# A change to a kernel

A Trainium2 kernel in Tile for eight cores. Each change is traced through the code before it is run; then its result is given, and at the end why.

## The inputs

From the reference program:

~~~python
kernel_name = 'mk_flamingo_gated_d1_seqx_r4_f0c29f'
~~~

The reference program's inputs, by name, type and shape, before any split over the cores:

~~~text
x: bfloat16 [64, 128, 512]
ctx_2048: bfloat16 [64, 128, 512]
g_xattn: bfloat16 [1]
g_ffn: bfloat16 [1]
L0_xattn_Wh: bfloat16 [4, 128, 128]
L0_xattn_wg_w: bfloat16 [512, 512]
L0_xattn_wo_w: bfloat16 [512, 512]
L0_xattn_gn_gamma: bfloat16 [512]
L0_xattn_gn_beta: bfloat16 [512]
L0_ffn_gate_w: bfloat16 [1408, 512]
L0_ffn_up_w: bfloat16 [1408, 512]
L0_ffn_down_w: bfloat16 [512, 1408]
L0_ffn_gate_s: bfloat16 [1408]
L0_ffn_up_s: bfloat16 [1408]
L0_ffn_down_s: bfloat16 [512]
~~~

## The kernel

This version passes the check below.

~~~python
import contextlib
import numpy as np
import ml_dtypes
from concourse import mybir
BF = mybir.dt.bfloat16
F32 = mybir.dt.float32
ALU = mybir.AluOpType
ACT = mybir.ActivationFunctionType
G8 = [list(range(8))]
NB = 8
H = 4
NJ = 11
FS = 704
def input_shard_spec():
    r = ("core_a", "core_b", "hbm")
    return {
        "x": (r, None, None),
        "ctx_2048": (r, None, None),
        "L0_ffn_gate_w": (r, None),
        "L0_ffn_up_w": (r, None),
        "L0_ffn_down_w": (r, None),
        "L0_ffn_gate_s": (r,),
        "L0_ffn_up_s": (r,),
        "L0_ffn_down_s": (r,),
    }
def _decay_T():
    gam = 1.0 - 2.0 ** (-5.0 - np.arange(H, dtype=np.float64))
    idx = np.arange(128, dtype=np.float64)
    expo = idx[None, :] - idx[:, None]
    d = np.where(expo[None] <= 0, gam[:, None, None] ** np.minimum(expo[None], 0.0), 0.0)
    dn = d / np.sqrt(d.sum(axis=-1))[:, None, :]
    dn = dn / np.sqrt(128.0)
    return np.ascontiguousarray(dn.transpose(2, 0, 1).reshape(128, H * 128)).astype(np.float32)
LAT = 0.3
class Buf:
    def __init__(self, pool, make):
        self.pool, self.make, self.t = pool, make, None
        self.users = 0
    def __call__(self):
        if self.t is None:
            self.t = self.make()
        return self.t
class Plan:
    def __init__(self):
        self.ops, self.writers, self.free = [], {}, {}
    def pool(self, name, n):
        self.free[name] = n
    def add(self, eng, dur, fn, r=(), w=(), prio=0.0, bufs=(), lag=0.0):
        deps = set()
        for t in r:
            deps.update(self.writers.get(t, ()))
        i = len(self.ops)
        for t in w:
            self.writers.setdefault(t, []).append(i)
        for b in bufs:
            b.users += 1
        self.ops.append((eng, dur, fn, sorted(deps), prio, list(bufs), lag))
        return i
    def emit(self):
        n = len(self.ops)
        finish, owned, left = {}, set(), {}
        for op in self.ops:
            for b in op[5]:
                left[b] = b.users
        waiting = set(range(n))
        busy, running, order, t = {}, [], [], 0.0
        releases = []
        while waiting or running:
            for e in [e for e in running if e[0] <= t + 1e-9]:
                running.remove(e)
                for b in self.ops[e[1]][5]:
                    left[b] -= 1
                    if left[b] == 0:
                        releases.append((t + LAT, b.pool))
            for x in [x for x in releases if x[0] <= t + 1e-9]:
                releases.remove(x)
                self.free[x[1]] += 1
            nxt = [e[0] for e in running] + [x[0] for x in releases]
            ready = []
            for i in waiting:
                eng, dur, fn, deps, prio, bufs, lag = self.ops[i]
                at, ok = 0.0, True
                for d in deps:
                    if d not in finish:
                        ok = False
                        break
                    f = finish[d] + (0.02 if self.ops[d][0] == eng else LAT)
                    at = max(at, f)
                if not ok:
                    continue
                if at > t + 1e-9:
                    nxt.append(at)
                    continue
                ready.append((prio, i))
            ready.sort()
            for prio, i in ready:
                eng, dur, fn, deps, _, bufs, lag = self.ops[i]
                if busy.get(eng, 0.0) > t + 1e-9:
                    nxt.append(busy[eng])
                    continue
                need = {}
                for b in bufs:
                    if b not in owned:
                        need[b.pool] = need.get(b.pool, 0) + 1
                if any(self.free[p] < c for p, c in need.items()):
                    continue
                for b in bufs:
                    if b not in owned:
                        owned.add(b)
                        self.free[b.pool] -= 1
                busy[eng] = t + dur
                finish[i] = t + dur + lag
                running.append((t + dur + lag, i))
                nxt += [t + dur, t + dur + lag]
                waiting.discard(i)
                order.append(i)
            nxt = [x for x in nxt if x > t + 1e-9]
            if not nxt:
                assert not waiting, "no progress"
                break
            t = min(nxt)
        self.times = (finish, order)
        for i in order:
            self.ops[i][2]()
def kernel(tc, ins, outs):
    nc = tc.nc
    out = outs[0]
    pe, dve, act, pool_e = nc.tensor, nc.vector, nc.scalar, nc.gpsimd
    ET = mybir.EngineType
    pl = Plan()
    add = pl.add
    ident_d = nc.inline_tensor(np.eye(128, dtype=np.float32).astype(ml_dtypes.bfloat16), name="ident_c")
    decay_d = nc.inline_tensor(_decay_T(), name="decay_c")
    with tc.sbuf_pool(name="sb", bufs=1) as P, tc.sbuf_pool(name="wk", bufs=2) as WK, \
            tc.psum_pool(name="psa", bufs=4) as PS, tc.psum_pool(name="psf", bufs=4) as PSF, \
            contextlib.ExitStack() as stack:
        pl.pool("ps", 4)
        pl.pool("pf", 4)
        def ps_buf(dt=F32):
            return Buf("ps", lambda: PS.tile([128, 512 if dt == F32 else 1024], dt, name="ps", tag="ps"))
        def pf_buf(dt=F32):
            return Buf("pf", lambda: PSF.tile([128, 512 if dt == F32 else 1024], dt, name="pf", tag="pf"))
        def wk_buf(shape, dt, tag, bufs):
            pl.free.setdefault(tag, bufs)
            return Buf(tag, lambda: WK.tile(shape, dt, name=tag, tag=tag, bufs=bufs))
        ident = P.tile([128, 128], BF, name="ident")
        X = P.tile([128, NB, 512], BF, name="X")
        C = P.tile([128, NB, 512], BF, name="C", tag="cv")
        wh = P.tile([128, H, 128], BF, name="wh")
        x_in, c_in = ins["x"], ins["ctx_2048"]
        nload = [0]
        def load(dst, src, kb, tok):
            nload[0] += 1
            add("SP", 0.06 + kb / 330.0, lambda: nc.sync.dma_start(out=dst, in_=src), w=[tok], prio=nload[0], lag=2.0)
        load(X[:, 0, :], x_in[0], 131, ("X", 0))
        load(C[:, 0, :], c_in[0], 131, ("C", 0))
        load(ident[:], ident_d[:, :], 33, "ident")
        load(wh[:], ins["L0_xattn_Wh"].rearrange("h d e -> d h e"), 131, "wh")
        for b in range(1, NB):
            load(X[:, b, :], x_in[b], 131, ("X", b))
            load(C[:, b, :], c_in[b], 131, ("C", b))
        decay = P.tile([128, H * 128], F32, name="decay")
        wg = P.tile([128, 4, 512], BF, name="wg")
        wo = P.tile([128, 4, 512], BF, name="wo")
        gw, uw, dw = ins["L0_ffn_gate_w"], ins["L0_ffn_up_w"], ins["L0_ffn_down_w"]
        gn = P.tile([128, 2, 512], BF, name="gn")
        un = P.tile([128, 2, 512], BF, name="un")
        dn = P.tile([64, 1408], BF, name="dn")
        gsc = P.tile([128, 2], BF, name="gsc")
        usc = P.tile([128, 2], BF, name="usc")
        dsc = P.tile([64, 1], BF, name="dsc")
        load(decay[:], decay_d[:, :], 262, "decay")
        for w, (src, t, s, ts) in enumerate(((gw, gn, ins["L0_ffn_gate_s"], gsc), (uw, un, ins["L0_ffn_up_s"], usc))):
            load(t[:, 0, :], src[0:128, :], 131, ("wn", w))
            load(t[:48, 1, :], src[128:176, :], 50, ("wn", w))
            load(ts[:, 0:1], s[0:128].unsqueeze(1), 5, ("wn", w))
            load(ts[:48, 1:2], s[128:176].unsqueeze(1), 5, ("wn", w))
            if w == 0:
                load(wg[:], ins["L0_xattn_wg_w"].rearrange("(k p) e -> p k e", p=128), 524, "wg")
        load(dn[:], dw[:, :], 180, ("wn", 2))
        load(dsc[:], ins["L0_ffn_down_s"][0:64].unsqueeze(1), 5, ("wn", 2))
        gb = P.tile([8, 128], BF, name="gb")
        load(gb[0:4, :], ins["L0_xattn_gn_gamma"].rearrange("(k p) -> k p", p=128), 5, "gb")
        load(gb[4:8, :], ins["L0_xattn_gn_beta"].rearrange("(k p) -> k p", p=128), 5, "gb")
        tg0 = P.tile([128, 2], BF, name="tg0")
        load(tg0[:, 0:1], ins["g_xattn"][:].partition_broadcast(128), 5, "tg0")
        load(tg0[:, 1:2], ins["g_ffn"][:].partition_broadcast(128), 5, "tg0")
        load(wo[:], ins["L0_xattn_wo_w"].rearrange("(k p) e -> p k e", p=128), 524, "wo")
        nhalf = P.tile([128, 8], F32, name="nhalf")
        warm = P.tile([128, 1], F32, name="warm")
        tg = P.tile([128, 2], F32, name="tg")
        add("POOL", 0.1, lambda: pool_e.memset(nhalf[:], -0.5), w=["nhalf"], prio=-100)
        add("ACT", 1.5, lambda: act.activation(warm[:], nhalf[:, 0:1], ACT.Silu), r=["nhalf"], prio=-100)
        recv = P.tile([128, 8, 64], BF, name="recv")
        AT = P.tile([128, H * 128], BF, name="AT")
        walls = [P.tile([128, 8, FS], BF, name="wall%d" % w) for w in range(3)]
        part = P.tile([128, H * 128], BF, name="part")
        stack.enter_context(tc.manual_schedule(engines={ET.PE, ET.DVE, ET.Activation, ET.Pool, ET.SP}))
        ccs = contextlib.ExitStack()
        cc0 = ccs.enter_context(tc.collective(
            replica_groups=G8, shared_outs=[recv[:], AT[:]] + [w[:] for w in walls], sems=5))
        def copy(eng, dst, src):
            return act.copy(dst, src) if eng == "ACT" else dve.tensor_copy(dst, src)
        whT = P.tile([128, H, 128], BF, name="whT")
        G = P.tile([128, H, 128], BF, name="G")
        tpw, gps = ps_buf(BF), ps_buf()
        def f():
            for h in range(H):
                pe.transpose(tpw()[:, h * 128:(h + 1) * 128], wh[:, h, :], ident[:])
        add("PE", 0.5, f, r=["wh", "ident"], w=["tpw"], prio=-50, bufs=[tpw])
        add("ACT", 0.5, lambda: act.copy(whT[:].rearrange("p h d -> p (h d)"), tpw()[:, 0:512]), r=["tpw"], w=["whT"], prio=-50, bufs=[tpw])
        def f():
            for h in range(H):
                pe.matmul(gps()[:, h * 128:(h + 1) * 128], whT[:, h, :], whT[:, h, :], start=True, stop=True)
        add("PE", 0.5, f, r=["whT"], w=["gps"], prio=-50, bufs=[gps])
        add("ACT", 0.5, lambda: act.copy(G[:].rearrange("p h d -> p (h d)"), gps()[:]), r=["gps"], w=["G"], prio=-50, bufs=[gps])
        def ln_ops(key, src, toks, eps, prio, bufs=()):
            mv = P.tile([128, 2], F32, name="mv_%s_%d" % key)
            rr = P.tile([128, 1], F32, name="rr_%s_%d" % key)
            def f():
                st = WK.tile([128, 6], F32, name="st", tag="st", bufs=2)
                vv = WK.tile([128, 1], F32, name="vv", tag="vv", bufs=3)
                dve.bn_stats(st[:], src())
                dve.bn_aggr(mv[:], st[:])
                dve.tensor_scalar(vv[:], mv[:, 1:2], eps, None, op0=ALU.add)
                hold[key] = vv
            add("DVE", 0.85, f, r=toks, w=[("mv",) + key], prio=prio, bufs=bufs)
            add("POOL", 0.6, lambda: pool_e.tensor_tensor(rr[:], hold[key][:], nhalf[:, 0:1], ALU.pow),
                r=[("mv",) + key, "nhalf"], w=[("rr",) + key], prio=prio)
            return mv, rr
        hold = {}
        xnT = P.tile([128, 4, NB, 128], BF, name="xnT")
        kT = P.tile([128, 4, NB, 128], BF, name="kT")
        kgT = P.tile([128, NB, H, 128], BF, name="kgT", tag="xg")
        sc = pf_buf()
        V = None
        sb_V = {}
        def get_V():
            if "V" not in sb_V:
                sb_V["V"] = P.tile([128, NB, 512], BF, name="V", tag="cv")
            return sb_V["V"]
        WT = P.tile([128, 4, NB * 128], BF, name="WT")
        for b in range(NB):
            def cchain(b=b):
                tpc, pkg = ps_buf(BF), ps_buf()
                def f():
                    for k in range(4):
                        pe.transpose(tpc()[:, k * 128:(k + 1) * 128], C[:, b, k * 128:(k + 1) * 128], ident[:])
                add("PE", 0.25, f, r=[("C", b), "ident"], w=[("tpc", b), "Cdone"], prio=b, bufs=[tpc])
                add("ACT", 0.48, lambda: act.copy(kT[:, :, b, :], tpc()[:, 0:512].rearrange("p (k s) -> p k s", k=4)),
                    r=[("tpc", b)], w=[("kT", b)], prio=b, bufs=[tpc])
                def f():
                    for h in range(H):
                        pe.matmul(pkg()[:, h * 128:(h + 1) * 128], G[:, h, :], kT[:, h, b, :], start=True, stop=True)
                add("PE", 0.25, f, r=[("kT", b), "G"], w=[("pkg", b)], prio=b, bufs=[pkg])
                add("ACT", 0.5, lambda: act.copy(kgT[:, b].rearrange("p h s -> p (h s)"), pkg()[:]),
                    r=[("pkg", b)], w=[("kgT", b)], prio=b, bufs=[pkg])
            def xchain(b=b):
                mv, rr = ln_ops(("l1", b), lambda: X[:, b, :], [("X", b)], 1e-5, b)
                xn, tpx = wk_buf([128, 512], BF, "xn", 2), ps_buf(BF)
                add("DVE", 0.33, lambda: dve.tensor_scalar(xn()[:], X[:, b, :], mv[:, 0:1], rr[:], op0=ALU.subtract, op1=ALU.mult),
                    r=[("rr", "l1", b)], w=[("xn", b)], prio=b - 0.5, bufs=[xn])
                def f():
                    for k in range(4):
                        pe.transpose(tpx()[:, k * 128:(k + 1) * 128], xn()[:, k * 128:(k + 1) * 128], ident[:])
                add("PE", 0.25, f, r=[("xn", b), "ident"], w=[("tpx", b)], prio=b - 0.5, bufs=[xn, tpx])
                add("DVE", 0.32, lambda: dve.tensor_copy(xnT[:, :, b, :], tpx()[:, 0:512].rearrange("p (k s) -> p k s", k=4)),
                    r=[("tpx", b)], w=[("xnT", b)], prio=b - 0.5, bufs=[tpx])
                def f():
                    for h in range(H):
                        pe.matmul(sc()[:, h * 128:(h + 1) * 128], kgT[:, b, h, :], xnT[:, h, b, :],
                                  start=(b == 0 and h == 0), stop=(b == NB - 1), skip_group_check=True)
                add("PE", 0.25, f, r=[("kgT", b), ("xnT", b), "sc"], w=["sc"], prio=b - 0.5, bufs=[sc])
            xchain()
            cchain()
        add("DVE", 0.65, lambda: dve.tensor_tensor(part[:], sc()[:], decay[:], ALU.mult), r=["sc", "decay"], w=["part", "kgdone"], prio=-20, bufs=[sc])
        def bcast(dst, src, sem, **kw):
            n = cc0.remote_dma_broadcast_einops(dst, src, remote_sem=cc0.sems[sem], **kw)
            cc0.wait_inc(cc0.sems[sem], n, acquire=[dst])
        add("POOL", 0.3, lambda: bcast(recv[:], part[:], 0, rearrange="R p (S c) -> S p R c", sizes={"c": 64}),
            r=["part"], w=["recv"], prio=-20, lag=1.1)
        pa = ps_buf()
        Ab = P.tile([128, 64], BF, name="Ab")
        Am = P.tile([128, 64], BF, name="Am")
        def f():
            for r in range(8):
                pe.matmul(pa()[:, 0:64], ident[:], recv[:, r, :], start=(r == 0), stop=(r == 7))
        add("PE", 0.3, f, r=["recv"], w=["pa"], prio=-20, bufs=[pa])
        add("ACT", 0.25, lambda: act.activation(Ab[:], pa()[:, 0:64], ACT.Abs), r=["pa"], w=["Ab"], prio=-20, bufs=[pa])
        add("DVE", 0.1, lambda: dve.tensor_scalar(Am[:], Ab[:], 1.0, None, op0=ALU.max), r=["Ab"], w=["Am"], prio=-20)
        add("POOL", 0.3, lambda: bcast(AT[:].rearrange("p (r c) -> p r c", r=8), Am[:], 1, repeat="R p c -> S p R c"),
            r=["Am"], w=["AT", "ATs"], prio=-20, lag=1.1)
        wst = [P.tile([128, FS], BF, name="wst%d" % w) for w in range(3)]
        dps = P.tile([64, 1408], BF, name="dps")
        net = ["ATs"]
        def share(w, prio):
            def f():
                bcast(walls[w][:], wst[w][:], 2 + w, repeat="R p f -> S p R f")
            prev = "ATs" if w == 0 else ("trig", w - 1)
            add("POOL", 0.3, f, r=[("wst", w), prev], w=[("trig", w)], prio=-19 + 0.1 * w)
            add("NET", 4.4, lambda: None, r=[("trig", w)], w=[("wall", w)], prio=w)
        for w, t, ts in ((0, gn, gsc), (1, un, usc)):
            def prep(w=w, t=t, ts=ts):
                sct, tp = wk_buf([128, 2, 512], BF, "wsc", 2), ps_buf(BF)
                def f():
                    dve.tensor_scalar(sct()[:, 0, :], t[:, 0, :], ts[:, 0:1], None, op0=ALU.mult)
                    dve.tensor_scalar(sct()[:48, 1, :], t[:48, 1, :], ts[:48, 1:2], None, op0=ALU.mult)
                add("DVE", 0.65, f, r=[("wn", w)], w=[("wsc", w)], prio=8.2 + w, bufs=[sct])
                def f():
                    tv = tp()[:, 0:FS].rearrange("p (k c) -> p k c", k=4)
                    for k in range(4):
                        pe.transpose(tv[:, k, 0:128], sct()[:, 0, k * 128:(k + 1) * 128], ident[:])
                        pe.transpose(tv[:, k, 128:176], sct()[:48, 1, k * 128:(k + 1) * 128], ident[:48, :48])
                add("PE", 0.5, f, r=[("wsc", w)], w=[("wtp", w)], prio=8.2 + w, bufs=[sct, tp])
                add("ACT", 0.7, lambda: act.copy(wst[w][:], tp()[:, 0:FS]), r=[("wtp", w)], w=[("wst", w)], prio=8.2 + w, bufs=[tp])
            prep()
            share(w, 0)
        def f():
            dnv = dn[:].rearrange("p (r c) -> p r c", r=8)
            dve.tensor_scalar(dps[:, 0:1024].rearrange("p (r c) -> p r c", r=8), dnv[:, :, 0:128], dsc[:, 0:1], None, op0=ALU.mult)
            dve.tensor_scalar(dps[:, 1024:1408].rearrange("p (r c) -> p r c", r=8), dnv[:, :, 128:176], dsc[:, 0:1], None, op0=ALU.mult)
        add("DVE", 1.0, f, r=[("wn", 2)], w=[("wsc", 2)], prio=10.2)
        tpd = ps_buf(BF)
        def f():
            for j in range(NJ):
                pe.transpose(tpd()[:, j * 64:(j + 1) * 64], dps[:, j * 128:(j + 1) * 128], ident[:64, :64])
        add("PE", 0.6, f, r=[("wsc", 2)], w=[("wtp", 2)], prio=10.2, bufs=[tpd])
        add("ACT", 0.7, lambda: act.copy(wst[2][:], tpd()[:, 0:FS]), r=[("wtp", 2)], w=[("wst", 2)], prio=10.2, bufs=[tpd])
        share(2, 0)
        tpg = ps_buf(BF)
        gbT = P.tile([128, 8], F32, name="gbT")
        add("PE", 0.1, lambda: pe.transpose(tpg()[:, 0:8], gb[:], ident[:8, :8]), r=["gb", "ident"], w=["tpg"], prio=11, bufs=[tpg])
        add("DVE", 0.1, lambda: dve.tensor_copy(gbT[:], tpg()[:, 0:8]), r=["tpg"], w=["gbT"], prio=11, bufs=[tpg])
        add("ACT", 0.25, lambda: act.activation(tg[:], tg0[:], ACT.Tanh), r=["tg0"], w=["tg"], prio=11)
        for b in range(NB):
            def vchain(b=b):
                pv = pf_buf()
                e = "ACT" if b % 2 else "DVE"
                def f():
                    for h in range(H):
                        pe.matmul(pv()[:, h * 128:(h + 1) * 128], kT[:, h, b, :], wh[:, h, :], start=True, stop=True)
                add("PE", 0.25, f, r=[("kT", b), "Cdone"], w=[("pv", b)], prio=8.1 + 0.5 * b, bufs=[pv])
                add(e, 0.6, lambda: copy(e, get_V()[:, b, :], pv()[:]), r=[("pv", b)], w=[("V", b)], prio=8.1 + 0.5 * b, bufs=[pv])
            vchain()
        for q in range(2):
            for e in range(4):
                def wchain(q=q, e=e):
                    pw = pf_buf()
                    def f():
                        for k in range(4):
                            pe.matmul(pw()[:], wg[:, k, e * 128:(e + 1) * 128], xnT[:, k, 4 * q:4 * q + 4, :], start=(k == 0), stop=(k == 3))
                    add("PE", 1.0, f, r=["wg"] + [("xnT", 4 * q + i) for i in range(4)], w=[("pw", q, e)], prio=10 + 4 * q, bufs=[pw])
                    add("ACT", 0.5, lambda: act.activation(WT[:, e, q * 512:(q + 1) * 512], pw()[:], ACT.Relu),
                        r=[("pw", q, e)], w=[("WT", q)], prio=10 + 4 * q, bufs=[pw])
                wchain()
        lf = P.tile([128, 2, 4, 8, 48], BF, name="lf")
        for w in range(2):
            def lchain(w=w):
                def f():
                    dve.tensor_copy(lf[:, w], walls[w][:].rearrange("p r (k c) -> p k r c", k=4)[:, :, :, 128:176])
                add("DVE", 0.9, f, r=[("wall", w)], w=[("lf", w)], prio=18)
            lchain()
        def w_block(w, k, j):
            if j < 8:
                return walls[w][:, j, k * 176:k * 176 + 128]
            q = 128 * (j - 8)
            return lf[:, w, k, :, :].rearrange("p r c -> p (r c)")[:, q:q + 128]
        x1 = P.tile([128, NB, 512], F32, name="x1")
        sb_x = {}
        def get_xn2T():
            if 0 not in sb_x:
                sb_x[0] = P.tile([128, 4, NB, 128], BF, name="xn2T", tag="xg")
            return sb_x[0]
        def attn_tail(b):
            pr = 20 + 10 * b - 15
            if b == 0:
                pr = -10
            po, tp, pw, tp2 = ps_buf(), ps_buf(BF), ps_buf(), ps_buf(BF)
            yn, yT, wy = [wk_buf([128, 512], BF, nm, 2) for nm in ("yn", "yT", "wy")]
            xn = wk_buf([128, 512], BF, "xn", 2)
            nm = P.tile([128, 1], F32, name="nm%d" % b)
            def f():
                for h in range(H):
                    pe.matmul(po()[:, h * 128:(h + 1) * 128], AT[:, h * 128:(h + 1) * 128], get_V()[:, b, h * 128:(h + 1) * 128], start=True, stop=True)
            add("PE", 0.27, f, r=["AT", ("V", b), ("wo_done", b - 2)], w=[("po", b)], prio=pr, bufs=[po])
            mv, rr = ln_ops(("o", b), lambda: po()[:], [("po", b)], 1e-3, pr, bufs=[po])
            add("DVE", 0.08, lambda: dve.scalar_tensor_tensor(nm[:], mv[:, 0:1], -1.0, rr[:], op0=ALU.mult, op1=ALU.mult),
                r=[("rr", "o", b)], w=[("nm", b)], prio=pr)
            add("ACT", 0.66, lambda: act.activation(yn()[:], po()[:], ACT.Identity, bias=nm[:], scale=rr[:]),
                r=[("nm", b)], w=[("yn", b)], prio=pr, bufs=[po, yn])
            def f():
                for k in range(4):
                    pe.transpose(tp()[:, k * 128:(k + 1) * 128], yn()[:, k * 128:(k + 1) * 128], ident[:])
            add("PE", 0.27, f, r=[("yn", b)], w=[("ytp", b)], prio=pr, bufs=[yn, tp])
            def f():
                for k in range(4):
                    act.activation(yT()[:, k * 128:(k + 1) * 128], tp()[:, k * 128:(k + 1) * 128], ACT.Identity,
                                   bias=gbT[:, 4 + k:5 + k], scale=gbT[:, k:k + 1])
            add("ACT", 1.1, f, r=[("ytp", b), "gbT"], w=[("yT", b)], prio=pr, bufs=[tp, yT])
            add("DVE", 0.33, lambda: dve.tensor_tensor(wy()[:].rearrange("p (k s) -> p k s", k=4), yT()[:].rearrange("p (k s) -> p k s", k=4),
                                                     WT[:, :, b * 128:(b + 1) * 128], ALU.mult),
                r=[("yT", b), ("WT", b // 4)], w=[("wy", b)], prio=pr, bufs=[yT, wy])
            def f():
                for k in range(4):
                    pe.matmul(pw()[:], wy()[:, k * 128:(k + 1) * 128], wo[:, k, :], start=(k == 0), stop=(k == 3))
            add("PE", 1.06, f, r=[("wy", b), "wo"], w=[("pwo", b), ("wo_done", b)], prio=pr, bufs=[wy, pw])
            add("DVE", 0.67, lambda: dve.scalar_tensor_tensor(x1[:, b, :], pw()[:], tg[:, 0:1], X[:, b, :], op0=ALU.mult, op1=ALU.add),
                r=[("pwo", b), "tg"], w=[("x1", b)], prio=pr, bufs=[pw])
            mv2, rr2 = ln_ops(("l2", b), lambda: x1[:, b, :], [("x1", b)], 1e-5, pr)
            add("DVE", 0.33, lambda: dve.tensor_scalar(xn()[:], x1[:, b, :], mv2[:, 0:1], rr2[:], op0=ALU.subtract, op1=ALU.mult),
                r=[("rr", "l2", b)], w=[("xn2", b)], prio=pr, bufs=[xn])
            def f():
                for k in range(4):
                    pe.transpose(tp2()[:, k * 128:(k + 1) * 128], xn()[:, k * 128:(k + 1) * 128], ident[:])
            add("PE", 0.27, f, r=[("xn2", b)], w=[("xtp", b)], prio=pr, bufs=[xn, tp2])
            add("DVE", 0.32, lambda: dve.tensor_copy(get_xn2T()[:, :, b, :], tp2()[:, 0:512].rearrange("p (k s) -> p k s", k=4)),
                r=[("xtp", b), "kgdone"], w=[("xn2T", b)], prio=pr, bufs=[tp2])
        def ffn(b):
            pr = 20 + 10 * b
            hd = wk_buf([128, 12, 128], BF, "hd", 3)
            for g in range(6):
                def group(g=g):
                    js = [2 * g, 2 * g + 1] if g < 5 else [10]
                    n = len(js) * 128
                    p = pf_buf()
                    sg = wk_buf([128, 256], BF, "sg", 3)
                    def f():
                        for w in range(2):
                            for i, j in enumerate(js):
                                for k in range(4):
                                    pe.matmul(p()[:, w * 256 + i * 128:w * 256 + (i + 1) * 128], w_block(w, k, j), get_xn2T()[:, k, b, :], start=(k == 0), stop=(k == 3))
                    add("PE", 0.53 * len(js), f, r=[("xn2T", b)] + ([("wall", 0), ("wall", 1)] if g < 4 else [("lf", 0), ("lf", 1)]),
                        w=[("pgu", b, g)], prio=pr + 0.1 * g, bufs=[p, hd])
                    add("ACT", 0.36, lambda: act.activation(sg()[:, 0:n], p()[:, 0:n], ACT.Silu), r=[("pgu", b, g)], w=[("sg", b, g)],
                        prio=pr + 0.1 * g, bufs=[p, sg])
                    add("DVE", 0.34, lambda: dve.tensor_tensor(hd()[:, 2 * g:2 * g + len(js), :].rearrange("p j s -> p (j s)"), p()[:, 256:256 + n], sg()[:, 0:n], ALU.mult),
                        r=[("sg", b, g)], w=[("hd", b)], prio=pr + 0.1 * g, bufs=[p, sg, hd])
                group()
            nh = 2 if b == NB - 1 else 1
            nc_ = 512 // nh
            for c in range(nh):
                def down(c=c):
                    p, ob, rx = pf_buf(), wk_buf([128, 512 // nh], BF, "ob%d" % nh, 2), wk_buf([128, 8, 512 // nh], BF, "rx%d" % nh, 3 if nh == 1 else 2)
                    cs = slice(c * nc_, (c + 1) * nc_)
                    def f():
                        for j in range(NJ):
                            pe.matmul(p()[:, 0:nc_], hd()[:, j, :], walls[2][:, c * 8 // nh:(c + 1) * 8 // nh, j * 64:(j + 1) * 64], start=(j == 0), stop=(j == NJ - 1))
                    add("PE", 2.93 / nh, f, r=[("hd", b), ("wall", 2)], w=[("pd", b, c)], prio=pr + 0.7, bufs=[p, hd])
                    add("DVE", 0.67 / nh, lambda: dve.scalar_tensor_tensor(ob()[:], p()[:, 0:nc_], tg[:, 1:2], x1[:, b, cs], op0=ALU.mult, op1=ALU.add),
                        r=[("pd", b, c)], w=[("ob", b, c)], prio=pr - 5, bufs=[p, ob])
                    def f():
                        with tc.collective(replica_groups=G8, shared_outs=[rx()[:]], sems=1) as cc:
                            n = cc.remote_dma_broadcast_einops(rx()[:], ob()[:], remote_sem=cc.sems[0], repeat="R p f -> S p R f")
                            cc.wait_inc(cc.sems[0], n, acquire=[rx()[:]])
                    add("POOL", 1.0, f, r=[("ob", b, c), ("trig", 2), "closed"], w=[("rx", b, c)], prio=pr, bufs=[ob, rx], lag=3.5 / nh)
                    add("SP", 3.3 / nh, lambda: nc.sync.dma_start(out=ov[b][:, :, cs], in_=rx()[:]), r=[("rx", b, c)], w=[], prio=1000 + b, bufs=[rx], lag=2.0)
                down()
        ov = out[:, :, :].rearrange("(r b) p d -> b p r d", b=NB)
        add("POOL", 0.01, lambda: cc_close(), r=[("trig", 2)], w=["closed"], prio=-10)
        def cc_close():
            ccs.close()
        for b in range(NB):
            attn_tail(b)
            ffn(b)
        pl.emit()
~~~

## The check

Each version is built for the chip and then run in the instruction-level simulator with its race detector on. The run must end, and the outputs must be finite and agree with the reference within bounds. A version can fail by a data race, a semaphore race, a deadlock, NaN or inf, wrong values, a read of memory that it has not written, or a refusal by the build. The simulator fills memory that was never written with NaN and refuses most reads of bytes that still belong to an earlier tile. Tile gives a tile its slot at its first write; tiles of one tag take their slots in the order in which the code first writes them, while other ready work may be reordered; a deadlock over slots is found when the kernel is built.

## Change 1, to the kernel above

~~~diff
--- before.py
+++ after.py
@@ -1,4 +1,5 @@
 import contextlib
+import functools
 import numpy as np
 import ml_dtypes
 from concourse import mybir
@@ -31,7 +32,7 @@
     dn = d / np.sqrt(d.sum(axis=-1))[:, None, :]
     dn = dn / np.sqrt(128.0)
     return np.ascontiguousarray(dn.transpose(2, 0, 1).reshape(128, H * 128)).astype(np.float32)
-LAT = 0.3
+LAT = 0.22
 class Buf:
     def __init__(self, pool, make):
         self.pool, self.make, self.t = pool, make, None
@@ -84,7 +85,7 @@
                     if d not in finish:
                         ok = False
                         break
-                    f = finish[d] + (0.02 if self.ops[d][0] == eng else LAT)
+                    f = finish[d] + ((0.13 if eng == "DVE" else 0.03) if self.ops[d][0] == eng else LAT)
                     at = max(at, f)
                 if not ok:
                     continue
@@ -151,14 +152,23 @@
         nload = [0]
         def load(dst, src, kb, tok):
             nload[0] += 1
-            add("SP", 0.06 + kb / 330.0, lambda: nc.sync.dma_start(out=dst, in_=src), w=[tok], prio=nload[0], lag=2.0)
-        load(X[:, 0, :], x_in[0], 131, ("X", 0))
-        load(C[:, 0, :], c_in[0], 131, ("C", 0))
-        load(ident[:], ident_d[:, :], 33, "ident")
-        load(wh[:], ins["L0_xattn_Wh"].rearrange("h d e -> d h e"), 131, "wh")
-        for b in range(1, NB):
+            add("SP", 0.06 + kb / 330.0, lambda: nc.sync.dma_start(out=dst, in_=src), w=[tok], prio=nload[0], lag=0.9)
+        def load_x(b):
             load(X[:, b, :], x_in[b], 131, ("X", b))
+        def load_c(b):
             load(C[:, b, :], c_in[b], 131, ("C", b))
+        add("SP", 1.1, lambda: None, prio=-1)
+        load_x(0)
+        load_c(0)
+        load(ident[:], ident_d[:, :], 60, "ident")
+        load_x(1)
+        load(wh[:], ins["L0_xattn_Wh"].rearrange("h d e -> d h e"), 240, "wh")
+        load_x(2)
+        load_c(1)
+        for b in range(3, NB):
+            load_x(b)
+            load_c(b - 1)
+        load_c(NB - 1)
         decay = P.tile([128, H * 128], F32, name="decay")
         wg = P.tile([128, 4, 512], BF, name="wg")
         wo = P.tile([128, 4, 512], BF, name="wo")
@@ -166,19 +176,18 @@
         gn = P.tile([128, 2, 512], BF, name="gn")
         un = P.tile([128, 2, 512], BF, name="un")
         dn = P.tile([64, 1408], BF, name="dn")
-        gsc = P.tile([128, 2], BF, name="gsc")
-        usc = P.tile([128, 2], BF, name="usc")
-        dsc = P.tile([64, 1], BF, name="dsc")
+        gsc = P.tile([128, 176], BF, name="gsc")
+        usc = P.tile([128, 176], BF, name="usc")
+        dsc = P.tile([128, 64], BF, name="dsc")
         load(decay[:], decay_d[:, :], 262, "decay")
         for w, (src, t, s, ts) in enumerate(((gw, gn, ins["L0_ffn_gate_s"], gsc), (uw, un, ins["L0_ffn_up_s"], usc))):
             load(t[:, 0, :], src[0:128, :], 131, ("wn", w))
             load(t[:48, 1, :], src[128:176, :], 50, ("wn", w))
-            load(ts[:, 0:1], s[0:128].unsqueeze(1), 5, ("wn", w))
-            load(ts[:48, 1:2], s[128:176].unsqueeze(1), 5, ("wn", w))
+            load(ts[:], s[:].partition_broadcast(128), 60, ("wn", w))
             if w == 0:
                 load(wg[:], ins["L0_xattn_wg_w"].rearrange("(k p) e -> p k e", p=128), 524, "wg")
         load(dn[:], dw[:, :], 180, ("wn", 2))
-        load(dsc[:], ins["L0_ffn_down_s"][0:64].unsqueeze(1), 5, ("wn", 2))
+        load(dsc[:], ins["L0_ffn_down_s"][:].partition_broadcast(128), 30, ("wn", 2))
         gb = P.tile([8, 128], BF, name="gb")
         load(gb[0:4, :], ins["L0_xattn_gn_gamma"].rearrange("(k p) -> k p", p=128), 5, "gb")
         load(gb[4:8, :], ins["L0_xattn_gn_beta"].rearrange("(k p) -> k p", p=128), 5, "gb")
@@ -217,18 +226,12 @@
         def ln_ops(key, src, toks, eps, prio, bufs=()):
             mv = P.tile([128, 2], F32, name="mv_%s_%d" % key)
             rr = P.tile([128, 1], F32, name="rr_%s_%d" % key)
-            def f():
-                st = WK.tile([128, 6], F32, name="st", tag="st", bufs=2)
-                vv = WK.tile([128, 1], F32, name="vv", tag="vv", bufs=3)
-                dve.bn_stats(st[:], src())
-                dve.bn_aggr(mv[:], st[:])
-                dve.tensor_scalar(vv[:], mv[:, 1:2], eps, None, op0=ALU.add)
-                hold[key] = vv
-            add("DVE", 0.85, f, r=toks, w=[("mv",) + key], prio=prio, bufs=bufs)
-            add("POOL", 0.6, lambda: pool_e.tensor_tensor(rr[:], hold[key][:], nhalf[:, 0:1], ALU.pow),
-                r=[("mv",) + key, "nhalf"], w=[("rr",) + key], prio=prio)
+            st = P.tile([128, 6], F32, name="st_%s_%d" % key)
+            add("DVE", 0.6, lambda: dve.bn_stats(st[:], src()), r=toks, w=[("st",) + key], prio=prio, bufs=bufs)
+            add("DVE", 0.075, lambda: dve.bn_aggr(mv[:], st[:]), r=[("st",) + key], w=[("mv",) + key], prio=prio)
+            add("POOL", 0.55, lambda: pool_e.tensor_scalar(rr[:], mv[:, 1:2], eps, -0.5, op0=ALU.add, op1=ALU.pow),
+                r=[("mv",) + key], w=[("rr",) + key], prio=prio)
             return mv, rr
-        hold = {}
         xnT = P.tile([128, 4, NB, 128], BF, name="xnT")
         kT = P.tile([128, 4, NB, 128], BF, name="kT")
         kgT = P.tile([128, NB, H, 128], BF, name="kgT", tag="xg")
@@ -280,52 +283,49 @@
         add("POOL", 0.3, lambda: bcast(recv[:], part[:], 0, rearrange="R p (S c) -> S p R c", sizes={"c": 64}),
             r=["part"], w=["recv"], prio=-20, lag=1.1)
         pa = ps_buf()
-        Ab = P.tile([128, 64], BF, name="Ab")
+        Ab = P.tile([128, 64], F32, name="Ab")
         Am = P.tile([128, 64], BF, name="Am")
         def f():
             for r in range(8):
                 pe.matmul(pa()[:, 0:64], ident[:], recv[:, r, :], start=(r == 0), stop=(r == 7))
         add("PE", 0.3, f, r=["recv"], w=["pa"], prio=-20, bufs=[pa])
-        add("ACT", 0.25, lambda: act.activation(Ab[:], pa()[:, 0:64], ACT.Abs), r=["pa"], w=["Ab"], prio=-20, bufs=[pa])
-        add("DVE", 0.1, lambda: dve.tensor_scalar(Am[:], Ab[:], 1.0, None, op0=ALU.max), r=["Ab"], w=["Am"], prio=-20)
+        def f():
+            dve.tensor_scalar(Ab[:], pa()[:, 0:64], -1.0, 1.0, op0=ALU.mult, op1=ALU.max)
+            dve.tensor_tensor(Am[:], Ab[:], pa()[:, 0:64], ALU.max)
+        add("DVE", 0.35, f, r=["pa"], w=["Am"], prio=-20, bufs=[pa])
         add("POOL", 0.3, lambda: bcast(AT[:].rearrange("p (r c) -> p r c", r=8), Am[:], 1, repeat="R p c -> S p R c"),
             r=["Am"], w=["AT", "ATs"], prio=-20, lag=1.1)
         wst = [P.tile([128, FS], BF, name="wst%d" % w) for w in range(3)]
-        dps = P.tile([64, 1408], BF, name="dps")
-        net = ["ATs"]
         def share(w, prio):
             def f():
                 bcast(walls[w][:], wst[w][:], 2 + w, repeat="R p f -> S p R f")
             prev = "ATs" if w == 0 else ("trig", w - 1)
             add("POOL", 0.3, f, r=[("wst", w), prev], w=[("trig", w)], prio=-19 + 0.1 * w)
-            add("NET", 4.4, lambda: None, r=[("trig", w)], w=[("wall", w)], prio=w)
+            add("NET", 4.0, lambda: None, r=[("trig", w)], w=[("wall", w)], prio=w, lag=0.6)
         for w, t, ts in ((0, gn, gsc), (1, un, usc)):
             def prep(w=w, t=t, ts=ts):
-                sct, tp = wk_buf([128, 2, 512], BF, "wsc", 2), ps_buf(BF)
-                def f():
-                    dve.tensor_scalar(sct()[:, 0, :], t[:, 0, :], ts[:, 0:1], None, op0=ALU.mult)
-                    dve.tensor_scalar(sct()[:48, 1, :], t[:48, 1, :], ts[:48, 1:2], None, op0=ALU.mult)
-                add("DVE", 0.65, f, r=[("wn", w)], w=[("wsc", w)], prio=8.2 + w, bufs=[sct])
+                tp = ps_buf(BF)
                 def f():
                     tv = tp()[:, 0:FS].rearrange("p (k c) -> p k c", k=4)
                     for k in range(4):
-                        pe.transpose(tv[:, k, 0:128], sct()[:, 0, k * 128:(k + 1) * 128], ident[:])
-                        pe.transpose(tv[:, k, 128:176], sct()[:48, 1, k * 128:(k + 1) * 128], ident[:48, :48])
-                add("PE", 0.5, f, r=[("wsc", w)], w=[("wtp", w)], prio=8.2 + w, bufs=[sct, tp])
-                add("ACT", 0.7, lambda: act.copy(wst[w][:], tp()[:, 0:FS]), r=[("wtp", w)], w=[("wst", w)], prio=8.2 + w, bufs=[tp])
+                        pe.transpose(tv[:, k, 0:128], t[:, 0, k * 128:(k + 1) * 128], ident[:])
+                        pe.transpose(tv[:, k, 128:176], t[:48, 1, k * 128:(k + 1) * 128], ident[:48, :48])
+                add("PE", 0.5, f, r=[("wn", w)], w=[("wtp", w)], prio=8.2 + w, bufs=[tp])
+                add("DVE", 0.65, lambda: dve.tensor_tensor(wst[w][:].rearrange("p (k c) -> p k c", k=4), tp()[:, 0:FS].rearrange("p (k c) -> p k c", k=4),
+                                                           ts[:].unsqueeze(1).to_broadcast([128, 4, 176]), ALU.mult),
+                    r=[("wtp", w)], w=[("wst", w)], prio=8.2 + w, bufs=[tp])
             prep()
             share(w, 0)
-        def f():
-            dnv = dn[:].rearrange("p (r c) -> p r c", r=8)
-            dve.tensor_scalar(dps[:, 0:1024].rearrange("p (r c) -> p r c", r=8), dnv[:, :, 0:128], dsc[:, 0:1], None, op0=ALU.mult)
-            dve.tensor_scalar(dps[:, 1024:1408].rearrange("p (r c) -> p r c", r=8), dnv[:, :, 128:176], dsc[:, 0:1], None, op0=ALU.mult)
-        add("DVE", 1.0, f, r=[("wn", 2)], w=[("wsc", 2)], prio=10.2)
         tpd = ps_buf(BF)
+        dnv = dn[:].rearrange("p (r c) -> p r c", r=8)
         def f():
             for j in range(NJ):
-                pe.transpose(tpd()[:, j * 64:(j + 1) * 64], dps[:, j * 128:(j + 1) * 128], ident[:64, :64])
-        add("PE", 0.6, f, r=[("wsc", 2)], w=[("wtp", 2)], prio=10.2, bufs=[tpd])
-        add("ACT", 0.7, lambda: act.copy(wst[2][:], tpd()[:, 0:FS]), r=[("wtp", 2)], w=[("wst", 2)], prio=10.2, bufs=[tpd])
+                cols = dnv[:, j, 0:128] if j < 8 else dnv[:, :, 16 * j:16 * j + 16]
+                pe.transpose(tpd()[:, j * 64:(j + 1) * 64], cols, ident[:64, :64])
+        add("PE", 0.6, f, r=[("wn", 2)], w=[("wtp", 2)], prio=10.2, bufs=[tpd])
+        add("DVE", 0.65, lambda: dve.tensor_tensor(wst[2][:].rearrange("p (j c) -> p j c", j=NJ), tpd()[:, 0:FS].rearrange("p (j c) -> p j c", j=NJ),
+                                                   dsc[:].unsqueeze(1).to_broadcast([128, NJ, 64]), ALU.mult),
+            r=[("wtp", 2)], w=[("wst", 2)], prio=10.2, bufs=[tpd])
         share(2, 0)
         tpg = ps_buf(BF)
         gbT = P.tile([128, 8], F32, name="gbT")
@@ -335,7 +335,7 @@
         for b in range(NB):
             def vchain(b=b):
                 pv = pf_buf()
-                e = "ACT" if b % 2 else "DVE"
+                e = "ACT"
                 def f():
                     for h in range(H):
                         pe.matmul(pv()[:, h * 128:(h + 1) * 128], kT[:, h, b, :], wh[:, h, :], start=True, stop=True)
@@ -346,25 +346,18 @@
             for e in range(4):
                 def wchain(q=q, e=e):
                     pw = pf_buf()
-                    def f():
-                        for k in range(4):
+                    def f(k0):
+                        for k in (k0, k0 + 1):
                             pe.matmul(pw()[:], wg[:, k, e * 128:(e + 1) * 128], xnT[:, k, 4 * q:4 * q + 4, :], start=(k == 0), stop=(k == 3))
-                    add("PE", 1.0, f, r=["wg"] + [("xnT", 4 * q + i) for i in range(4)], w=[("pw", q, e)], prio=10 + 4 * q, bufs=[pw])
+                    for k0 in (0, 2):
+                        add("PE", 0.53, functools.partial(f, k0), r=["wg", ("pw", q, e)] + [("xnT", 4 * q + i) for i in range(4)], w=[("pw", q, e)], prio=10 + 4 * q - 0.1 * k0, bufs=[pw])
                     add("ACT", 0.5, lambda: act.activation(WT[:, e, q * 512:(q + 1) * 512], pw()[:], ACT.Relu),
                         r=[("pw", q, e)], w=[("WT", q)], prio=10 + 4 * q, bufs=[pw])
                 wchain()
-        lf = P.tile([128, 2, 4, 8, 48], BF, name="lf")
-        for w in range(2):
-            def lchain(w=w):
-                def f():
-                    dve.tensor_copy(lf[:, w], walls[w][:].rearrange("p r (k c) -> p k r c", k=4)[:, :, :, 128:176])
-                add("DVE", 0.9, f, r=[("wall", w)], w=[("lf", w)], prio=18)
-            lchain()
         def w_block(w, k, j):
             if j < 8:
                 return walls[w][:, j, k * 176:k * 176 + 128]
-            q = 128 * (j - 8)
-            return lf[:, w, k, :, :].rearrange("p r c -> p (r c)")[:, q:q + 128]
+            return walls[w][:, :, k * 176 + 16 * j:k * 176 + 16 * j + 16]
         x1 = P.tile([128, NB, 512], F32, name="x1")
         sb_x = {}
         def get_xn2T():
@@ -384,19 +377,30 @@
                     pe.matmul(po()[:, h * 128:(h + 1) * 128], AT[:, h * 128:(h + 1) * 128], get_V()[:, b, h * 128:(h + 1) * 128], start=True, stop=True)
             add("PE", 0.27, f, r=["AT", ("V", b), ("wo_done", b - 2)], w=[("po", b)], prio=pr, bufs=[po])
             mv, rr = ln_ops(("o", b), lambda: po()[:], [("po", b)], 1e-3, pr, bufs=[po])
-            add("DVE", 0.08, lambda: dve.scalar_tensor_tensor(nm[:], mv[:, 0:1], -1.0, rr[:], op0=ALU.mult, op1=ALU.mult),
-                r=[("rr", "o", b)], w=[("nm", b)], prio=pr)
-            add("ACT", 0.66, lambda: act.activation(yn()[:], po()[:], ACT.Identity, bias=nm[:], scale=rr[:]),
-                r=[("nm", b)], w=[("yn", b)], prio=pr, bufs=[po, yn])
+            if b < 2:
+                add("DVE", 0.63, lambda: dve.tensor_scalar(yn()[:], po()[:], mv[:, 0:1], rr[:], op0=ALU.subtract, op1=ALU.mult),
+                    r=[("rr", "o", b)], w=[("yn", b)], prio=pr, bufs=[po, yn])
+            else:
+                add("DVE", 0.08, lambda: dve.scalar_tensor_tensor(nm[:], mv[:, 0:1], -1.0, rr[:], op0=ALU.mult, op1=ALU.mult),
+                    r=[("rr", "o", b)], w=[("nm", b)], prio=pr)
+                add("ACT", 0.66, lambda: act.activation(yn()[:], po()[:], ACT.Identity, bias=nm[:], scale=rr[:]),
+                    r=[("nm", b)], w=[("yn", b)], prio=pr, bufs=[po, yn])
             def f():
                 for k in range(4):
                     pe.transpose(tp()[:, k * 128:(k + 1) * 128], yn()[:, k * 128:(k + 1) * 128], ident[:])
             add("PE", 0.27, f, r=[("yn", b)], w=[("ytp", b)], prio=pr, bufs=[yn, tp])
-            def f():
-                for k in range(4):
+            na = 2 if b < 2 else 4
+            def f():
+                for k in range(na):
                     act.activation(yT()[:, k * 128:(k + 1) * 128], tp()[:, k * 128:(k + 1) * 128], ACT.Identity,
                                    bias=gbT[:, 4 + k:5 + k], scale=gbT[:, k:k + 1])
-            add("ACT", 1.1, f, r=[("ytp", b), "gbT"], w=[("yT", b)], prio=pr, bufs=[tp, yT])
+            add("ACT", 0.345 * na, f, r=[("ytp", b), "gbT"], w=[("yT", b)], prio=pr, bufs=[tp, yT])
+            if na < 4:
+                def f():
+                    for k in range(na, 4):
+                        dve.tensor_scalar(yT()[:, k * 128:(k + 1) * 128], tp()[:, k * 128:(k + 1) * 128], gbT[:, k:k + 1], gbT[:, 4 + k:5 + k],
+                                          op0=ALU.mult, op1=ALU.add)
+                add("DVE", 0.4, f, r=[("ytp", b), "gbT"], w=[("yT", b)], prio=pr, bufs=[tp, yT])
             add("DVE", 0.33, lambda: dve.tensor_tensor(wy()[:].rearrange("p (k s) -> p k s", k=4), yT()[:].rearrange("p (k s) -> p k s", k=4),
                                                      WT[:, :, b * 128:(b + 1) * 128], ALU.mult),
                 r=[("yT", b), ("WT", b // 4)], w=[("wy", b)], prio=pr, bufs=[yT, wy])
@@ -407,7 +411,7 @@
             add("DVE", 0.67, lambda: dve.scalar_tensor_tensor(x1[:, b, :], pw()[:], tg[:, 0:1], X[:, b, :], op0=ALU.mult, op1=ALU.add),
                 r=[("pwo", b), "tg"], w=[("x1", b)], prio=pr, bufs=[pw])
             mv2, rr2 = ln_ops(("l2", b), lambda: x1[:, b, :], [("x1", b)], 1e-5, pr)
-            add("DVE", 0.33, lambda: dve.tensor_scalar(xn()[:], x1[:, b, :], mv2[:, 0:1], rr2[:], op0=ALU.subtract, op1=ALU.mult),
+            add("DVE", 0.46, lambda: dve.tensor_scalar(xn()[:], x1[:, b, :], mv2[:, 0:1], rr2[:], op0=ALU.subtract, op1=ALU.mult),
                 r=[("rr", "l2", b)], w=[("xn2", b)], prio=pr, bufs=[xn])
             def f():
                 for k in range(4):
@@ -429,37 +433,55 @@
                             for i, j in enumerate(js):
                                 for k in range(4):
                                     pe.matmul(p()[:, w * 256 + i * 128:w * 256 + (i + 1) * 128], w_block(w, k, j), get_xn2T()[:, k, b, :], start=(k == 0), stop=(k == 3))
-                    add("PE", 0.53 * len(js), f, r=[("xn2T", b)] + ([("wall", 0), ("wall", 1)] if g < 4 else [("lf", 0), ("lf", 1)]),
+                    add("PE", 0.53 * len(js), f, r=[("xn2T", b)] + [("wall", 0), ("wall", 1)],
                         w=[("pgu", b, g)], prio=pr + 0.1 * g, bufs=[p, hd])
                     add("ACT", 0.36, lambda: act.activation(sg()[:, 0:n], p()[:, 0:n], ACT.Silu), r=[("pgu", b, g)], w=[("sg", b, g)],
                         prio=pr + 0.1 * g, bufs=[p, sg])
                     add("DVE", 0.34, lambda: dve.tensor_tensor(hd()[:, 2 * g:2 * g + len(js), :].rearrange("p j s -> p (j s)"), p()[:, 256:256 + n], sg()[:, 0:n], ALU.mult),
                         r=[("sg", b, g)], w=[("hd", b)], prio=pr + 0.1 * g, bufs=[p, sg, hd])
                 group()
-            nh = 2 if b == NB - 1 else 1
-            nc_ = 512 // nh
-            for c in range(nh):
-                def down(c=c):
-                    p, ob, rx = pf_buf(), wk_buf([128, 512 // nh], BF, "ob%d" % nh, 2), wk_buf([128, 8, 512 // nh], BF, "rx%d" % nh, 3 if nh == 1 else 2)
-                    cs = slice(c * nc_, (c + 1) * nc_)
+            pieces = [(0, 512)] if b < NB - 2 else ([(0, 256), (256, 256)] if b == NB - 2 else [(0, 256), (256, 128), (384, 128)])
+            for c, (c0, cn) in enumerate(pieces):
+                def down(c=c, c0=c0, cn=cn):
+                    p, ob, rx = pf_buf(), wk_buf([128, cn], BF, "ob%d" % cn, 2), wk_buf([128, 8, cn], BF, "rx%d" % cn, 3 if cn == 256 else 2)
+                    cs = slice(c0, c0 + cn)
                     def f():
                         for j in range(NJ):
-                            pe.matmul(p()[:, 0:nc_], hd()[:, j, :], walls[2][:, c * 8 // nh:(c + 1) * 8 // nh, j * 64:(j + 1) * 64], start=(j == 0), stop=(j == NJ - 1))
-                    add("PE", 2.93 / nh, f, r=[("hd", b), ("wall", 2)], w=[("pd", b, c)], prio=pr + 0.7, bufs=[p, hd])
-                    add("DVE", 0.67 / nh, lambda: dve.scalar_tensor_tensor(ob()[:], p()[:, 0:nc_], tg[:, 1:2], x1[:, b, cs], op0=ALU.mult, op1=ALU.add),
+                            pe.matmul(p()[:, 0:cn], hd()[:, j, :], walls[2][:, c0 // 64:(c0 + cn) // 64, j * 64:(j + 1) * 64], start=(j == 0), stop=(j == NJ - 1))
+                    add("PE", 2.93 * cn / 512, f, r=[("hd", b), ("wall", 2)], w=[("pd", b, c)], prio=pr - 2 + 0.1 * c, bufs=[p, hd])
+                    add("DVE", 0.67 * cn / 512 + 0.06, lambda: dve.scalar_tensor_tensor(ob()[:], p()[:, 0:cn], tg[:, 1:2], x1[:, b, cs], op0=ALU.mult, op1=ALU.add),
                         r=[("pd", b, c)], w=[("ob", b, c)], prio=pr - 5, bufs=[p, ob])
-                    def f():
-                        with tc.collective(replica_groups=G8, shared_outs=[rx()[:]], sems=1) as cc:
-                            n = cc.remote_dma_broadcast_einops(rx()[:], ob()[:], remote_sem=cc.sems[0], repeat="R p f -> S p R f")
-                            cc.wait_inc(cc.sems[0], n, acquire=[rx()[:]])
-                    add("POOL", 1.0, f, r=[("ob", b, c), ("trig", 2), "closed"], w=[("rx", b, c)], prio=pr, bufs=[ob, rx], lag=3.5 / nh)
-                    add("SP", 3.3 / nh, lambda: nc.sync.dma_start(out=ov[b][:, :, cs], in_=rx()[:]), r=[("rx", b, c)], w=[], prio=1000 + b, bufs=[rx], lag=2.0)
+                    if b < NB - 2:
+                        def f():
+                            with tc.collective(replica_groups=G8, shared_outs=[rx()[:]], sems=1) as cc:
+                                n = cc.remote_dma_broadcast_einops(rx()[:], ob()[:], remote_sem=cc.sems[0], repeat="R p f -> S p R f")
+                                cc.wait_inc(cc.sems[0], n, acquire=[rx()[:]])
+                        add("POOL", 0.8, f, r=[("ob", b, c), ("trig", 2), "closed"], w=[("rx", b, c), "sent"], prio=pr, bufs=[ob, rx], lag=3.5)
+                    else:
+                        i = len(last)
+                        last.append(rx)
+                        def f():
+                            cc = last_cc()
+                            n = cc.remote_dma_broadcast_einops(rx()[:], ob()[:], remote_sem=cc.sems[i], repeat="R p f -> S p R f")
+                            cc.wait_inc(cc.sems[i], n, acquire=[rx()[:]])
+                        add("POOL", 0.3, f, r=[("ob", b, c), "opened"], w=[("rx", b, c)], prio=pr + i, bufs=[ob, rx], lag=3.5 * cn / 512 + 0.4)
+                    add("SP", 3.3 * cn / 512, lambda: nc.sync.dma_start(out=ov[b][:, :, cs], in_=rx()[:]), r=[("rx", b, c)], w=[], prio=1000 + b, bufs=[rx], lag=2.0)
                 down()
+        last, lcc = [], []
+        def last_cc():
+            return lcc[0]
         ov = out[:, :, :].rearrange("(r b) p d -> b p r d", b=NB)
         add("POOL", 0.01, lambda: cc_close(), r=[("trig", 2)], w=["closed"], prio=-10)
         def cc_close():
             ccs.close()
+        closer = contextlib.ExitStack()
+        def open_last():
+            lcc.append(closer.enter_context(tc.collective(replica_groups=G8, shared_outs=[b()[:] for b in last], sems=len(last))))
         for b in range(NB):
             attn_tail(b)
+            if b == NB - 2:
+                add("POOL", 0.3, open_last, r=["sent"], w=["opened"], prio=1)
             ffn(b)
         pl.emit()
+        for x in lcc:
+            closer.close()
~~~

### Trace

1. Hunks in order.
 - `functools` import; `LAT` 0.3 to 0.22; same-engine gap 0.02 to 0.13 on DVE and 0.03 elsewhere.
 - Loads: `lag` 2.0 to 0.9, a 1.1 dummy SP op, new order X0, C0, ident, X1, wh, X2, C1, X3, C2, and so on.
 - `gsc`, `usc`, `dsc` become partition-broadcast rows.
 - `ln_ops`: split into bn_stats, bn_aggr and a Pool `tensor_scalar`; `vv` and `hold` go.
 - `Ab` moves to DVE, where `Am` already was.
 - Weight scales are applied after the transposes; `dps`, `wsc` and `lf` go; remainder blocks are 16 columns from each of 8 ranks.
 - V copies all go to ACT; `wchain` is split in two.
 - `attn_tail` shares work between DVE and ACT for b<2.
 - Last two blocks: five pieces in one collective with 5 semaphores; tags `rx256`, `rx128`, `ob256`, `ob128`.

2. Timing constants. `emit` runs a list schedule and then calls `self.ops[i][2]()` in `order`. So these numbers decide program order, and Tile derives dependencies from program order. A read placed before its write is a read of nothing. Question: does every operation name its producers? Dependencies are taken at `add` time: `deps.update(self.writers.get(t, ()))`. A writer added later is not seen.

3. Search for tokens read before their writer is added. In the block loop, `xchain()` is called before `cchain()`. The `sc` matmul in `xchain` has `r=[("kgT", b), ("xnT", b), "sc"]`, while `w=[("kgT", b)]` is added in `cchain(b)`, later. So `sc(b)` depends only on `xnT(b)` and the previous `sc`. Its place after the kgT copy rests on timing alone, and the times must be computed.

4. Old constants, b=0. X0 finishes at 0.457+2=2.457, C0 2.914, ident 3.074, wh 3.531.
 - G path: tpw 3.831–4.331, whT copy 4.631–5.131, gps 5.431–5.931, G copy 6.231–6.731, pkg0 7.031–7.281. ACT then holds kT2 from 6.731 and kT3 from 7.211 to 7.691. The kgT0 copy starts at 7.691.
 - X path: stats 2.757–3.607, rr 3.907–4.507, xn0 5.138–5.468 behind the b=1 stats, tpx0 after gps at 5.931–6.181. DVE runs the b=2 and b=3 stats until 7.168, then the xnT0 copy to 7.488. `sc(0)` is ready at 7.788.
 The write is emitted at 7.691 and the read at 7.788. That agrees with a passing kernel, with a margin near 0.1.

5. New load times. SP starts at 1.1; 131 costs 0.457, 60 costs 0.242, 240 costs 0.787. Finishes with lag 0.9: X0 2.457, C0 2.914, ident 3.156, X1 3.613, wh 4.400, X2 4.857, C1 5.314, X3 5.771. wh is 0.87 later than before.

6. wh is visible to PE at 4.620: tpw 4.62–5.12; whT copy 5.34–5.84; gps 6.06–6.56; G copy 6.78–7.28; pkg0 7.50–7.75 at the earliest; kgT0 copy no earlier than 7.97. kT0 (ACT, 3.846–4.326) and kT1 (ACT, 6.004–6.484) only share the engine and cannot make this earlier.

7. New X path. bn_stats0 2.677–3.277; aggr0 3.407–3.482; Pool 3.702–4.252; xn0 4.472–4.802 (bn_stats1 runs 3.833–4.433 and does not delay it); tpx0 5.022–5.272. aggr1 takes 4.802–4.877 and bn_stats2 5.077–5.677, so the xnT0 copy runs 5.677–5.997. `sc(0)` is ready at 6.217.

8. Can anything hold `sc(0)` back until 7.97? PE is busy with gps until 6.56. Then `sc(0)` has prio -0.5, ahead of tpx1 (0.5, ready near 6.55). Its buffer is one of four `pf` slots; V chains wait on `Cdone` (C7 finishes at 10.34) and `wchain` on the late `wg`, so a slot is free. `sc(0)` is emitted at 6.56. The copy `act.copy(kgT[:, b]...)` is emitted at least 1.4 later. The matmul reads `kgT[:, 0, h, :]` when no instruction has yet written any byte of `kgT`. Tile cannot add a RAW edge to a write that comes later in the program; the tile has not even a slot, since a slot comes at the first write. The margin of at least 1.4 dwarfs arithmetic error here.

9. Scales. `s[:]` has 176 entries; `tv[p,k,c]` times `ts[c]` equals the former per-row scale. `tp` is the only PSUM tensor input, and the output is in SBUF. For down, `dsc[c]` scales column c of each [128,64] block. Remainder: `dnv[:, :, 16*j:16*j+16]` for j=8 is columns 128–143 of each rank, and `w_block` takes `k*176+128` onward over all ranks: the same order. These close.

10. `Ab`: max(-pa,1), then max with pa, gives max(|pa|,1); each instruction has one PSUM tensor. `ln_ops`: (var+eps)^-0.5, all written before being read through the `mv` tokens. `wchain`: the second half lists `("pw", q, e)`, whose writer exists by then, and `start` only holds at k=0. These close.

11. `yT` halves: ACT and DVE read one bank of `tp` with no plan edge between them. The Trainium skill says that even two reads of one bank and quadrant by these engines collide. Tile's bank tracking orders any two engines on one bank of a tensor, so it closes.

12. Last collective: `open_last` needs `"sent"`, whose writers for b=0..5 exist when it is added before `ffn(6)`. `last` has five entries by emission: three `rx256` on 3 slots, two `rx128` on 2 slots, no slot reused. Each piece has its own semaphore. `closer.close()` runs after all stores are emitted. No fault.

13. Space: removed `dps` 2816, `lf` 6144, `wsc` 4096 bytes; added about 8.7 KiB for the rx/ob tiles and 2 KiB of small ones. The total falls.

14. Weighing. One fault stands: the new order emits the first score matmul before kgT is written, on every run, since `emit` is deterministic. It is met near the start, ahead of any value comparison. The expected form is a read of never-written memory; a build-time complaint about the unallocated tile, or NaN, is a less likely label.

Verdict before the run: it reads memory that it has not written, or goes out of bounds (chance of passing: 8 in 100).

### Result

The version was refused by the build.

~~~text
AssertionError: tensor_scalar on nc.gpsimd: op0=add and op1=pow must each be one of bypass, add, subtract, mult, max, min, is_equal, is_gt, is_ge, is_le, is_lt, the Pool engine's TENSOR_SCALAR op set (neuron-cc: NCC_IXCG966 "Instruction engine check failed (Pool)"; a bit-vector op pair is a Vector-engine-only form there, NCC_IBIR766). not_equal and the bit-vector ops run on nc.vector.tensor_scalar; divide, pow, mod and abs_max on neither engine's tensor_scalar
~~~

## Trying a fix

The message says that the Pool engine's tensor_scalar takes neither op0 nor op1 as pow. The changed ln_ops issues pool_e.tensor_scalar(rr[:], mv[:, 1:2], eps, -0.5, op0=ALU.add, op1=ALU.pow), so the first emitted one stops the build. The earlier code added eps on DVE and used Pool's tensor_tensor with ALU.pow and nhalf. The repair restores that accepted pair, with one vv tile per key, so no slot is reused and the split stays. Vector's tensor_scalar would not do, since it lacks pow too. Behind this stands the fault of steps 3 to 8: xchain() registers the score matmul before cchain() registers the kgT writer, so its token gives no edge. Calling cchain() first supplies it under any timing constants.

~~~diff
--- before.py
+++ after.py
@@ -229,7 +229,11 @@
             st = P.tile([128, 6], F32, name="st_%s_%d" % key)
             add("DVE", 0.6, lambda: dve.bn_stats(st[:], src()), r=toks, w=[("st",) + key], prio=prio, bufs=bufs)
-            add("DVE", 0.075, lambda: dve.bn_aggr(mv[:], st[:]), r=[("st",) + key], w=[("mv",) + key], prio=prio)
-            add("POOL", 0.55, lambda: pool_e.tensor_scalar(rr[:], mv[:, 1:2], eps, -0.5, op0=ALU.add, op1=ALU.pow),
-                r=[("mv",) + key], w=[("rr",) + key], prio=prio)
+            vv = P.tile([128, 1], F32, name="vv_%s_%d" % key)
+            def f():
+                dve.bn_aggr(mv[:], st[:])
+                dve.tensor_scalar(vv[:], mv[:, 1:2], eps, None, op0=ALU.add)
+            add("DVE", 0.25, f, r=[("st",) + key], w=[("mv",) + key], prio=prio)
+            add("POOL", 0.6, lambda: pool_e.tensor_tensor(rr[:], vv[:], nhalf[:, 0:1], ALU.pow),
+                r=[("mv",) + key, "nhalf"], w=[("rr",) + key], prio=prio)
             return mv, rr
         xnT = P.tile([128, 4, NB, 128], BF, name="xnT")
@@ -275,6 +279,6 @@
                                   start=(b == 0 and h == 0), stop=(b == NB - 1), skip_group_check=True)
                 add("PE", 0.25, f, r=[("kgT", b), ("xnT", b), "sc"], w=["sc"], prio=b - 0.5, bufs=[sc])
+            cchain()
             xchain()
-            cchain()
         add("DVE", 0.65, lambda: dve.tensor_tensor(part[:], sc()[:], decay[:], ALU.mult), r=["sc", "decay"], w=["part", "kgdone"], prio=-20, bufs=[sc])
         def bcast(dst, src, sem, **kw):
~~~

Both instructions of the eps and power pair are forms that the passing kernel used, and the mv token orders them across DVE and Pool. The score matmul now has a real edge from the kgT copy, and no PSUM slot cycle arises. The 24 vv tiles take well under 1 KiB per partition, less than the change freed. The remaining risk is a refusal hidden so far, chiefly of the three-dimensional stationary blocks of w_block or the transposes of dnv. Chance of passing: 72 in 100.

The patched version was refused by the build.

~~~text
AssertionError: matmul: the stationary operand (lhsT) lowers to [[1408, 64], [176, 8], [1, 16]], which must be a [K, M] pattern with exactly one free dimension (got 3 dims including the partition dim); slice or rearrange lhsT so its free dims merge (the compiler back end: "RHS AP can only have one free dimension")
~~~

### A second try, on top of the first

The first fault is gone: the Pool refusal no longer appears, and a second refusal, which it hid, now shows. A stationary operand may have one free dimension. The pattern [[1408, 64], [176, 8], [1, 16]] is dnv[:, :, 16 * j:16 * j + 16]: 64 partitions with rows of 1408, 8 ranks 176 apart, 16 columns each. Steps of 176 do not merge with runs of 16. The change brought this in when it dropped dps. The same slip stands in w_block, whose remainder spans 8 ranks 704 apart as lhsT, since it dropped lf. Both need a packed copy. The 48 remainder columns per rank go into dl and lf as 384 contiguous ones, cut at 128 * (j - 8) in both, so the hidden order agrees; the scales stay after the transposes.

~~~diff
--- before.py
+++ after.py
@@ -323,9 +323,12 @@
         tpd = ps_buf(BF)
         dnv = dn[:].rearrange("p (r c) -> p r c", r=8)
+        dl = P.tile([64, 384], BF, name="dl")
+        add("DVE", 0.3, lambda: dve.tensor_copy(dl[:].rearrange("p (r c) -> p r c", r=8), dnv[:, :, 128:176]),
+            r=[("wn", 2)], w=["dl"], prio=10.2)
         def f():
             for j in range(NJ):
-                cols = dnv[:, j, 0:128] if j < 8 else dnv[:, :, 16 * j:16 * j + 16]
+                cols = dnv[:, j, 0:128] if j < 8 else dl[:, 128 * (j - 8):128 * (j - 7)]
                 pe.transpose(tpd()[:, j * 64:(j + 1) * 64], cols, ident[:64, :64])
-        add("PE", 0.6, f, r=[("wn", 2)], w=[("wtp", 2)], prio=10.2, bufs=[tpd])
+        add("PE", 0.6, f, r=[("wn", 2), "dl"], w=[("wtp", 2)], prio=10.2, bufs=[tpd])
         add("DVE", 0.65, lambda: dve.tensor_tensor(wst[2][:].rearrange("p (j c) -> p j c", j=NJ), tpd()[:, 0:FS].rearrange("p (j c) -> p j c", j=NJ),
                                                    dsc[:].unsqueeze(1).to_broadcast([128, NJ, 64]), ALU.mult),
@@ -359,8 +362,16 @@
                         r=[("pw", q, e)], w=[("WT", q)], prio=10 + 4 * q, bufs=[pw])
                 wchain()
+        lf = P.tile([128, 2, 4, 8, 48], BF, name="lf")
+        for w in range(2):
+            def lchain(w=w):
+                def f():
+                    dve.tensor_copy(lf[:, w], walls[w][:].rearrange("p r (k c) -> p k r c", k=4)[:, :, :, 128:176])
+                add("DVE", 0.9, f, r=[("wall", w)], w=[("lf", w)], prio=18)
+            lchain()
         def w_block(w, k, j):
             if j < 8:
                 return walls[w][:, j, k * 176:k * 176 + 128]
-            return walls[w][:, :, k * 176 + 16 * j:k * 176 + 16 * j + 16]
+            q = 128 * (j - 8)
+            return lf[:, w, k, :, :].rearrange("p r c -> p (r c)")[:, q:q + 128]
         x1 = P.tile([128, NB, 512], F32, name="x1")
         sb_x = {}
@@ -438,5 +449,5 @@
                                 for k in range(4):
                                     pe.matmul(p()[:, w * 256 + i * 128:w * 256 + (i + 1) * 128], w_block(w, k, j), get_xn2T()[:, k, b, :], start=(k == 0), stop=(k == 3))
-                    add("PE", 0.53 * len(js), f, r=[("xn2T", b)] + [("wall", 0), ("wall", 1)],
+                    add("PE", 0.53 * len(js), f, r=[("xn2T", b)] + ([("wall", 0), ("wall", 1)] if g < 4 else [("lf", 0), ("lf", 1)]),
                         w=[("pgu", b, g)], prio=pr + 0.1 * g, bufs=[p, hd])
                     add("ACT", 0.36, lambda: act.activation(sg()[:, 0:n], p()[:, 0:n], ACT.Silu), r=[("pgu", b, g)], w=[("sg", b, g)],
~~~

Every stationary operand now has one contiguous free dimension. The lf copy is the form that passed before, and the tokens dl and lf order each copy ahead of its readers. By count lf takes 6144 bytes and dl 768, leaving about 190 KiB of the 208 KiB per partition in use. Still unproved are the broadcast scale operand on DVE and the last collective with its five semaphores, where a race or a further refusal could still hide. Chance of passing: 75 in 100.

The patched version passed the check.

The patched version passed the check but was not run on a chip. The run confirms that the mended forms build together and that the values agree. It shows nothing of the `cchain()` swap alone. The patch cures both refusals. It gives up the removal of `lf`, so the last two groups wait for DVE copies. "Both need a packed copy" is too strong: `dn`'s remainder could be loaded packed.

## Why change 1 failed

Each op of a Pool `tensor_scalar` must be in that engine's op set, and `pow` is not; the rule comes from the message. Before the change, `dve.tensor_scalar` did the add, and `pow` reached Pool only as `tensor_tensor` against `nhalf`.

The second refusal has its own rule, also from its message: a stationary operand has one free dimension, so its free dims must merge. A transpose falls under it too, since its input is the stationary operand. `dps` and `lf` had kept every remainder block packed. Moving operands are not bound by it: `down` passes `walls[2]` with two free dimensions as the moving operand.

On a chip. The build refuses this version, so no program exists and nothing reaches a chip.

The trace in hindsight. Step 10 went wrong. It closed `ln_ops` with "(var+eps)^-0.5, all written before being read", testing the arithmetic and the order but never whether `op1=ALU.pow` is a legal op of Pool's `tensor_scalar`. The diff showed the clue: the removed code put only `pow` on Pool, against a column of the memset tile `nhalf`, and kept the add apart, a detour that a legal fused form would make pointless.

Step 9 missed the second refusal. It checked that the remainder columns of `dnv` and `w_block` come in "the same order", which holds, but not the shape of the slices as stationary operands. The removed `dps` and `lf` were the clue.

Steps 3 to 8 named another fault: `sc` has no plan dependency on `kgT`, because `xchain()` is called before `cchain()`. The missing dependency is real in the printed code, and the first try supplied it. That this version would have failed there is likely, but no run met it: the build stopped first, and the swap was never run apart from the other edits.

Step 14 also said that one fault stands and expected a memory read, without weighing the builder's checks on ops and operands.

Two smaller slips change no conclusion. Step 7 starts tpx0 at 5.022, while step 6 has PE on tpw until 5.12; tpx0 runs 5.12–5.37, and the xnT0 copy still starts at 5.677. Step 13 puts the growth of the rx and ob tiles at about 8.7 KiB, but by the printed shapes and buffer counts rx stays at 32 KiB per partition and ob grows by 0.5 KiB.

To carry over. When a change adds or alters a `tensor_scalar` on Pool, fused or not, check each of `op0` and `op1` against that engine's op set; an older form that used a constant tile for `pow` is a hint that the fused form is not allowed. When a change drops a packing copy, check that the free dims of each stationary operand, a transpose's input included, still merge into one.
